# A change to a kernel

A Trainium2 kernel in raw Bass. Each change is traced through the code before it is run; then its result is given, and at the end why.

## The inputs

The reference program's inputs, by name, type and shape:

~~~text
x: float32 [4, 256, 512]
ctx_4096: float32 [4, 1601, 512]
L0_xattn_Wq: float32 [512, 512]
L0_xattn_Wk: float32 [512, 128]
L0_xattn_Wv: float32 [512, 128]
L0_xattn_Wo: float32 [512, 512]
L0_ffn_gate_w: float32 [16, 512]
L0_ffn_u: float32 [896, 512]
L0_ffn_g: float32 [896, 512]
L0_ffn_d: float32 [512, 896]
~~~

## The kernel

This version passes the check below. Parts that the changes do not touch are left out, as marked.

~~~python
from contextlib import ExitStack
import concourse.bass as bass
from concourse import mybir
F32 = mybir.dt.float32
F32R = mybir.dt.float32r
U32 = mybir.dt.uint32
ACT = mybir.ActivationFunctionType
ALU = mybir.AluOpType
AX = mybir.AxisListType
P = 128
B, S, D = 4, 256, 512
SK = 1601
C = D // P
# ... lines 14 to 16 left out
TILES = (SK + P - 1) // P
LAST = SK - (TILES - 1) * P
GROUPS = B * KV
# ... lines 20 to 25 left out
E, INTER = 16, 56
# ... lines 27 to 33 left out
KB = 1024
# ... lines 35 to 37 left out
AT_TURNED = 41 * KB
# ... lines 39 to 43 left out
AT_WT = AT_XN + 32 * KB
AT_GATE = 181 * KB
AT_WO_PARTS = 185 * KB
AT_GATE_RAW = 201 * KB
AT_EXPAND = 204 * KB
class Plan:
    pass
class Programs:
    def __init__(self, sync, gpsimd, tensor, scalar, vector):
        self.sync, self.gpsimd, self.tensor, self.scalar, self.vector = sync, gpsimd, tensor, scalar, vector
def k_base(nc):
    return (nc.sbuf_base + 63) // 64 * 64
def product(pe, out, lhsT, rhs, chunks, first=True, last=True, between=None):
    steps = [(p, q, c) for p, q in PARTS for c in chunks]
    for i, (p, q, c) in enumerate(steps):
        mm = pe.matmul(out, lhsT(p, c), rhs(q, c), start=first and i == 0,
                       stop=last and i == len(steps) - 1)
        if between and (i + 1) % len(chunks) == 0:
            between()
    return mm
def project(nc, k):
    base = [k_base(nc) + AT_EARLY_END]
    def sb(name, shape, dt):
        size = 4
        for n in shape[1:]:
            size *= n
        t = nc.alloc_sbuf_tensor_at(name, shape, dt, offset=base[0])
        base[0] += (size + 63) // 64 * 64
        return t
    def sem(name):
        return k.sem(name)
    wraw = sb("wraw", [P, C, D + 2 * P], F32)
    w = [sb(f"w{n}", [P, C, D + 2 * P], F32R) for n in ("hi", "lo")]
    tok = [sb(f"tok{i}", [P, 4, D], F32) for i in range(2)]
    tokT = [[k.at(f"tokT{n}{i}", [P, C, 4 * P], AT_TURNED + 8 * KB * (2 * i + j), F32R)
             for j, n in enumerate(("hi", "lo"))] for i in range(2)]
    out = [[sb(f"out{n}{i}", [P, 4 * P], F32R) for n in ("hi", "lo")] for i in range(2)]
    vT = k.at("vT", [P, 4 * P], AT_WO - 2 * KB)
    stats = sb("stats", [P, 8, 6], F32)
    mean_var = sb("mean_var", [P, 8, 2], F32)
    std = sb("std", [P, 8], F32)
    rstd = sb("rstd", [P, 8], F32)
    assert base[0] - k_base(nc) <= AT_EXPAND
    band = [k.at(f"band{i}", [2 * E, F], AT_TURNED + 32 * KB + 4 * KB * i) for i in range(2)]
    turn_bank = [k.bank[:, i, :] for i in range(3)]
    kq_bank = [k.bank[:, 4 + i, :] for i in range(2)]
    vt_bank, v_bank = k.bank[:, 6, :], k.bank[:, 7, :]
    w_loaded = [sem(f"w_loaded{i}") for i in range(3)]
    w_ready = sem("w_ready")
    w_hi_done = sem("w_hi_done")
    id_zero = sem("id_zero")
    id_ready = sem("id_ready")
    tok_loaded = [sem(f"tok_loaded{i}") for i in range(2)]
    stats_ready = sem("stats_ready")
    var_ready = sem("var_ready")
    eps_ready = sem("eps_ready")
    std_ready = sem("std_ready")
    rstd_ready = sem("rstd_ready")
    ln_done = sem("ln_done")
    turned = sem("turned")
    turn_hi = sem("turn_hi")
    turn_lo = sem("turn_lo")
    kq_ready = sem("kq_ready")
    kq_hi = sem("kq_hi")
    kq_lo = sem("kq_lo")
    stored = [sem(f"stored{i}") for i in range(2)]
    vt_ready = sem("vt_ready")
    vt_copied = sem("vt_copied")
    v_ready = sem("v_ready")
    v_free = sem("v_free")
    consts = sem("consts")
    x_tok = k.x.rearrange("b s d -> (b s) d")
    QU = 8
    X_TILES = B * S // P
    def tiles(r):
        return 4 if r < 3 else 1
    def rows(r):
        return P if r < 3 else LAST
    def bank_no(r, j):
        return (4 * r + j) % 3
# ... lines 124 to 142 stand in the diff
                sp.wait_ge(turned, first_tile(b, r - 2) + 4)
            src = k.ctx[bass.ds(b, 1), 512 * r:512 * r + P * (tiles(r) - 1) + rows(r), :]
# ... lines 145 to 169 stand in the diff
                if r < 3:
                    store_k(b - 1, r + 1)
            store_k(b, 0)
        with sp.Fori(1, B - 1) as b:
            batch(b)
        for i in range(2):
            sp.wait_ge(stored[i], 32 * (QU // 2 + 2))
        for i in range(2):
            k.load(sp, 0, i)
        batch(B - 1)
        for raw, w_dram in ((k.g_raw, k.g), (k.u_raw, k.u)):
            sp.dma_start(raw[:], w_dram.rearrange("(m p) d -> p m d", p=P)).then_inc(k.gu_loaded, 16)
        for r in range(1, 4):
            store_k(B - 1, r)
    def gpsimd(pool):
        nc.gpsimd.memset(k.ident[:], 0.0).then_inc(id_zero, 1)
# ... lines 186 to 192 stand in the diff
            nc.gpsimd.tensor_tensor(w[1][:, :, lo:hi], wraw[:, :, lo:hi], w[0][:, :, lo:hi].bitcast(F32),
                                    ALU.subtract).then_inc(w_ready, 1)
        pool.wait_ge(w_ready, 3)
        for i in range(2):
            k.fix_rows(pool, i)
        nc.gpsimd.memset(k.expand[:].bitcast(F32), 0.0).then_inc(consts, 1)
        nc.gpsimd.iota(k.expert_no[:], [[1, E]], base=0, channel_multiplier=0,
                       allow_small_or_imprecise_dtypes=True).then_inc(consts, 1)
        for i in range(2):
            nc.gpsimd.memset(band[i][:], 0.5).then_inc(consts, 1)
        pool.wait_ge(consts, 4)
        for i in range(2):
            nc.gpsimd.affine_select(out=band[i][:], in_=band[i][:], compare_op=ALU.is_ge, fill=0.0,
                                    base=INTER * E * i, pattern=[[1, F]], channel_multiplier=-INTER
                                    ).then_inc(consts, 1)
            pool.wait_ge(consts, 5 + 2 * i)
            nc.gpsimd.affine_select(out=band[i][:], in_=band[i][:], compare_op=ALU.is_ge, fill=0.0,
                                    base=INTER - 1 - INTER * E * i, pattern=[[-1, F]], channel_multiplier=INTER
                                    ).then_inc(consts, 1)
            pool.wait_ge(consts, 6 + 2 * i)
        nc.gpsimd.tensor_tensor(k.expand[0:2 * E, :], band[0][:], band[1][:], ALU.add).then_inc(consts, 1)
    def tensor(pe):
        early = iter(range(UNITS))
        def row():
            step = next(early, None)
            if step is not None:
# ... lines 219 to 231 stand in the diff
                                      tok[r % 2][0:np_, j, P * c:P * (c + 1)], k.ident[0:np_, 0:np_])
                mm.then_inc(turned, 1)
                if between and j % 2 == 1:
# ... lines 235 to 256 stand in the diff
            n, np_ = tiles(r), rows(r)
            pe.wait_ge(turn_lo, first_tile(b, r) + n)
            cols = P * (n - 1) + np_ + np_ % 2
            product(pe, vt_bank[:, 0:cols], lambda p, c: w[p][:, c, D + P:D + 2 * P],
# ... lines 261 to 267 stand in the diff
            pe.wait_ge(v_free, 4 * b + r + 1)
            for j in range(n):
# ... lines 270 to 282 stand in the diff
            unit(B - 1, r, following(B - 1, r) if r < 3 else None, row)
        for _ in range(UNITS):
            row()
    def scalar(act):
        act.sem_inc(v_free, 1)
        def turn_part(slot, j, t, np_, bank):
            act.wait_ge(turned, t + 1)
# ... lines 290 to 307 stand in the diff
                nc.scalar.activation(out[n % 2][0][:], kq_bank[n % 2], ACT.Copy).then_inc(kq_hi, 1)
        def unit(b, r, then):
            if then:
                turn_ctx(*then, FIRST_TILES)
            n, np_ = tiles(r), rows(r)
            cols = P * (n - 1) + np_
            act.wait_ge(vt_ready, 4 * b + r + 1)
# ... lines 315 to 338 stand in the diff
            unit(B - 1, r, following(B - 1, r) if r < 3 else None)
    def vector(dve):
        dve.sem_inc(k.rows_free, 3)
        def turn_part(slot, j, t, np_, bank):
            dve.wait_ge(turn_hi, t + 1)
            src = turn_bank[bank].rearrange("p (c n) -> p c n", c=C)[:, :, 0:np_]
            hi, lo = (tokT[slot][p][:, :, P * j:P * j + np_] for p in range(2))
            nc.vector.tensor_tensor(lo, src, hi.bitcast(F32), ALU.subtract).then_inc(turn_lo, 1)
        early = iter(range(UNITS))
        def row():
            step = next(early, None)
            if step is not None:
                k.rows_step_dve(dve, 0, 0, step)
        def turn_ctx(b, r, some, between=None):
            for j in some[:tiles(r)]:
                turn_part(r % 2, j, first_tile(b, r) + j, rows(r), bank_no(r, j))
                if between and j % 2 == 1:
                    between()
        def kq_part(n, slot, cols):
            dve.wait_ge(kq_hi, n + 1)
            nc.vector.tensor_tensor(out[slot][1][:, 0:cols], kq_bank[slot][:, 0:cols],
# ... lines 360 to 366 stand in the diff
                    turn_ctx(*then, some, between)
# ... lines 368 to 379 stand in the diff
            dve.wait_ge(std_ready, u + 1)
# ... lines 381 to 396 stand in the diff
            unit(B - 1, r, following(B - 1, r) if r < 3 else None, row)
        for _ in range(UNITS):
            row()
    k.consts, k.stored, k.v_free, k.kq_lo, k.v_done = consts, stored, v_free, kq_lo, v_ready
    k.all_stored, k.all_v, k.all_kq = 32 * (QU // 2 + 2 * B), 4 * B, QU + 4 * B
    return Programs(sync, gpsimd, tensor, scalar, vector)
def attend(nc, k):
    base = [k_base(nc) + AT_WORK]
    def sb(name, shape, dt):
        size = 4
        for n in shape[1:]:
            size *= n
        t = nc.alloc_sbuf_tensor_at(name, shape, dt, offset=base[0])
        base[0] += (size + 63) // 64 * 64
        return t
    def sem(name):
        return k.sem(name)
    ks, qs = [None] * FOUR, [None] * FOUR
    def operands(i):
        ks[i] = sb(f"ks{i}", [P, SK], F32R)
        qs[i] = sb(f"qs{i}", [P, QC], F32R)
    operands(0)
    piece_max = [sb(f"piece_max{i}", [P, UNITS], F32) for i in range(2)]
    neg_max = [sb(f"neg_max{i}", [P, NQ], F32) for i in range(2)]
    max_hi = [sb(f"max_hi{i}", [NQ, P], F32R) for i in range(2)]
    max_lo = [sb(f"max_lo{i}", [NQ, P], F32R) for i in range(2)]
    operands(1)
    assert base[0] - k_base(nc) <= AT_EARLY_END
    assert base[0] - k_base(nc) >= AT_RES
    operands(2)
    assert base[0] - k_base(nc) >= AT_XN
    operands(3)
    vg = [sb(f"vg{i}", [P, TILES, 2 * HD], F32) for i in range(2)]
    probs = [sb(f"probs{i}", [P, QC], F32) for i in range(FOUR)]
    pv = [sb(f"pv{i}", [P, S], F32) for i in range(2)]
    sums = sb("sums", [P, FOUR * QC // P], F32)
    inv_sums = sb("inv_sums", [P, FOUR * QC // P], F32)
    inv = sb("inv", [P, 2, S], F32)
    att = sb("att", [P, 2, S], F32)
    tick = sb("tick", [P, 1], F32)
    assert base[0] - k_base(nc) <= AT_GATE
    d_raw = k.at("d_raw", [P, C, F], AT_WO_PARTS)
    gate_raw = k.at("gate_raw", [E, D], AT_GATE_RAW)
    early_bank = [k.bank[:, i, :] for i in (3, 0, 1, 2)]
    score_bank = [k.bank[:, 2 * i:2 * i + 2, :].rearrange("p b n -> p (b n)") for i in range(2)]
    pv_bank = k.bank[:, 4, 0:S]
    row_bank = [k.bank[:, 5 + i, :] for i in range(3)]
    fixed_rows = sem("fixed_rows")
    loaded = [sem(f"qk_loaded{i}") for i in range(FOUR)]
    max_loaded = [sem(f"max_loaded{i}") for i in range(FOUR)]
    rows_ready = sem("rows_ready")
    rows_free = sem("rows_free")
    max_ready = sem("max_ready")
    max_split = sem("max_split")
    scores_ready = sem("scores_ready")
    probs_ready = sem("probs_ready")
    v_ready = sem("vg_ready")
    pv_done = sem("pv_done")
    pv_free = sem("pv_free")
    pv_moved = [sem(f"pv_moved{i}") for i in range(2)]
    sums_loaded = sem("sums_loaded")
    inv_ready = sem("inv_ready")
    inv_stored = sem("inv_stored")
    inv_loaded = sem("inv_loaded")
    att_ready, att_hi, att_lo = sem("att_ready"), sem("att_hi"), sem("att_lo")
    d_loaded, gate_loaded, wo_loaded = sem("d_loaded"), sem("gate_loaded"), sem("wo_loaded")
    turned = sem("w_turned")
    copied = [sem(f"w_copied{i}") for i in range(2)]
    gate_lo = sem("gate_lo")
    wo_hi, wo_lo = sem("wo_hi"), sem("wo_lo")
    w_hi, w_lo = sem("w_hi"), sem("w_lo")
    TURNS = GROUPS // FOUR
    MOVES = 16 * (REP + 1)
    FIXED = 3 * FOUR + 4
    AHEAD = TILES + 6
    ONE_BANK = 22
    PER_TURN = FOUR * (UNITS + 1)
    def keys(t):
        return P if t < TILES - 1 else LAST
    def units(part):
        return range(UNITS * part // TILES, UNITS * (part + 1) // TILES)
    def row_steps(g, i, t, last):
        ahead, part = divmod(t + AHEAD - TILES, TILES)
        g, i = g + 1 + ahead, i + 1 + ahead
        steps = []
        for u in units(part):
# ... lines 483 to 487 left out
    def index(g, step, last=False):
        if step == "max":
            return (UNITS + 1) * (g + 1) + (2 if not last else -1)
        if isinstance(g, int) and g == 0:
            return step
        return (UNITS + 1) * g - 1 + step + (step >= 3)
    def bank_of(g, step):
        if isinstance(g, int) and g == 0 and step != "max":
            return early_bank[0 if step < ONE_BANK else 1 + (step - ONE_BANK) % 3]
        return row_bank[index(0 if step == "max" or (isinstance(g, int) and g == 0) else 3, step) % 3]
    def first_rows(do):
        for part in range(AHEAD - TILES):
            for u in units(part):
# ... lines 501 to 504 left out
    def raw_blocks(n):
        m = n % FC
        if n < 2 * FC:
            return [(k.g_raw, k.u_raw)[n // FC][:, m, P * c:P * (c + 1)] for c in range(C)]
        if n < 3 * FC:
            return [d_raw[:, c, P * m:P * (m + 1)] for c in range(C)]
        return [gate_raw[:, P * c:P * (c + 1)] for c in range(C)]
    def turned_home(n):
# ... lines 513 to 515 left out
        if n < 3 * FC:
            return k.dT_full[:, m, :].rearrange("p (c n) -> p c n", c=C)
# ... lines 518 to 520 left out
    def turned_bank(n):
        return k.bank[:, n % 4, 0:C * width(n)]
    def turn_slots(last):
        return [divmod(s, TILES) for s in range(1, FOUR * TILES + (0 if last else 1))]
    def stage1_done(engine):
        engine.wait_ge(k.v_done, k.all_v)
        engine.wait_ge(k.v_free, k.all_v + 1)
        engine.wait_ge(k.kq_lo, k.all_kq)
        for i in range(2):
            engine.wait_ge(k.stored[i], k.all_stored)
# ... lines 531 to 535 left out
    def gpsimd(pool):
# ... lines 537 to 544 left out
        def copy(h, i):
            for rows, t0, t1 in ((P, 0, TILES - 1), (LAST, TILES - 1, TILES)):
                src = k.v[0:rows, bass.ds(h + i // FOUR, 1), t0:t1, HD * (i % FOUR):HD * (i % FOUR + 1)]
                nc.gpsimd.tensor_copy(vg[i % 2][0:rows, t0:t1, 0:HD],
# ... lines 549 to 573 left out
        def copy_next(h, i):
            pool.wait_ge(pv_done, TILES * (FOUR * h + i + 1))
# ... lines 576 to 578 left out
        with pool.Fori(1, TURNS - 1) as h:
# ... lines 580 to 587 left out
    def load(sp, h, i):
        g = FOUR * h + i
        for part in range(2):
            sp.dma_start(ks[i][2 * HD * part:2 * HD * (part + 1), :].bitcast(F32),
                         k.k_dram[part, bass.ds(HD * g, HD), :].partition_broadcast(2)
                         ).then_inc(loaded[i], 16)
            src = k.q_dram[part, bass.ds(REP * HD * g, REP * HD), :].rearrange("(h d) q -> d h q", h=REP)
            for row in (HD * part, HD * (part + 2)):
                sp.dma_start(qs[i][row:row + HD, :].bitcast(F32).rearrange("d (h q) -> d h q", h=REP),
                             src).then_inc(loaded[i], 16)
    def sync(sp):
        def put_max(g, i, last=False):
            sp.wait_ge(rows_free, index(g, "max", last) + 1 + 3)
            for n, src in enumerate((max_hi, max_lo)):
# ... lines 602 to 636 left out
        def group(h, i, first):
            put_max(FOUR * h + i + 1, i + 1)
            sp.wait_ge(scores_ready, TILES * (FOUR * h + i + 1))
# ... lines 640 to 646 left out
        with sp.Fori(1, TURNS - 1) as h:
# ... lines 648 to 650 left out
        for i in range(FOUR):
# ... lines 652 to 655 left out
            if i == FOUR - 1:
                sp.wait_ge(scores_ready, TILES * (GROUPS - 1) + 1)
# ... lines 658 to 662 left out
    def rows_step_pe(pe, g, i, step, last=False):
# ... lines 664 to 666 left out
        if isinstance(g, int) and g == 0 and step != "max" and step < ONE_BANK:
# ... lines 668 to 670 left out
        if step == "max":
            pe.transpose(bank[0:NQ, 0:P], neg_max[i % 2][:], k.ident[:]).then_inc(rows_ready, 1)
            return
        if isinstance(g, int) and g < 2 and step == 0:
# ... lines 675 to 681 left out
    def tensor(pe):
        def rows_step(g, i, step, last=False):
            rows_step_pe(pe, g, i, step, last)
        def scores(h, i, t):
            if t == 0:
                pe.wait_ge(max_loaded[i % FOUR], 32 * (h + i // FOUR + 1))
            s = TILES * i + t
            for half in range(2):
                mm = pe.matmul(score_bank[s % 2][0:keys(t), 512 * half:512 * (half + 1)],
                               ks[i % FOUR][0:SROWS, P * t:P * t + keys(t)],
                               qs[i % FOUR][0:SROWS, 512 * half:512 * (half + 1)], start=True, stop=True)
            mm.then_inc(scores_ready, 1)
        def p_v(h, i, t):
            g, s = FOUR * h + i, TILES * i + t
            pe.wait_ge(probs_ready, TILES * g + t + 1)
# ... lines 697 to 699 left out
            for j in range(REP):
                mm = pe.matmul(pv_bank[32 * j:32 * (j + 1), :], vg[i % 2][0:keys(t), t, :],
                               probs[s % FOUR][0:keys(t), S * j:S * (j + 1)],
                               start=t == 0, stop=t == TILES - 1)
            mm.then_inc(pv_done, 1)
        def slot(h, i, t, last):
# ... lines 706 to 708 left out
            p_v(h, *divmod(TILES * i + t - 1, TILES))
        def turn_weights(n):
# ... lines 711 to 716 left out
            for c, blk in enumerate(raw_blocks(n)):
                mm = pe.transpose(turned_bank(n)[:, w * c:w * (c + 1)], blk, k.ident[0:w, 0:w])
            mm.then_inc(turned, 1)
# ... lines 720 to 725 left out
        pe.wait_ge(k.kq_lo, k.all_kq)
# ... lines 727 to 738 left out
        with pe.Fori(0, TURNS - 1) as h:
# ... lines 740 to 743 left out
        p_v(TURNS - 1, FOUR - 1, TILES - 1)
    def scalar(act):
# ... lines 746 to 749 left out
        for n in range(0, W_UNITS, 2):
            act.wait_ge(turned, n + 1)
            nc.scalar.activation(turned_home(n), turned_bank(n).rearrange("p (c n) -> p c n", c=C), ACT.Copy
                                 ).then_inc(copied[0], 1)
        def exponential(h, i, t):
            s = TILES * i + t
            act.wait_ge(scores_ready, TILES * FOUR * h + s + 1)
            nc.scalar.activation(probs[s % FOUR][0:keys(t), :], score_bank[s % 2][0:keys(t), :], ACT.Exp,
                                 scale=HD ** -0.5).then_inc(probs_ready, 1)
        def take_pv(h, i):
            g = FOUR * h + i
            act.wait_ge(pv_done, TILES * (g + 1))
# ... lines 762 to 764 left out
        with act.Fori(0, TURNS - 1) as h:
# ... lines 766 to 792 left out
    def vector(dve):
# ... lines 794 to 796 left out
        def copy_weights(n):
            src = turned_bank(n).rearrange("p (c n) -> p c n", c=C)
            if n % 2:
                dve.wait_ge(turned, n + 1)
# ... lines 801 to 814 left out
        nc.vector.tensor_tensor(k.gateT[1][:, :, 0:E], turned_bank(n).rearrange("p (c n) -> p c n", c=C),
# ... lines 816 to 820 left out
        with dve.Fori(0, TURNS - 1) as h:
# ... lines 822 to 831 left out
        dve.wait_ge(scores_ready, TILES * (GROUPS - 2))
        dve.wait_ge(v_ready, 2 * GROUPS)
        for i, (w, parts) in enumerate(((k.gT_full, k.gT), (k.uT_full, k.uT), (k.dT_full, k.dT))):
# ... lines 835 to 845 left out
def mix(nc, k):
# ... lines 847 to 849 left out
    NT = B * T
# ... lines 851 to 858 left out
    xn = [tiny(f"xn{t}", [P, D]) for t in range(2)]
    stats, mean_var = tiny("stats3", [P, NT, 6]), tiny("mean_var3", [P, NT, 2])
# ... lines 861 to 869 left out
    ltT = k.at("ltT", [E, B * S], AT_ATT)
    wo_bank = [k.bank[:, i, :] for i in range(T)]
    turn_bank = [k.bank[:, 2 + i, :] for i in range(2)]
# ... lines 873 to 877 left out
    stats_ready = sem("stats3_ready")
# ... lines 879 to 882 left out
    turned = sem("xn_turned")
    turn_hi, turn_lo = sem("xn_hi"), sem("xn_lo")
# ... lines 885 to 895 left out
    def tensor(pe):
        def project_out(t):
# ... lines 898 to 902 left out
            product(pe, wo_bank[t % 2], lambda p, c: k.att[p][:, C * b + c, col:col + P],
                    lambda p, c: k.wo_part[p][:, c, :], range(C)).then_inc(wo_ready, 1)
        def turn(t):
            pe.wait_ge(xn_ready, t + 1)
            if t >= 2:
                pe.wait_ge(turn_lo, t - 1)
            for c in range(C):
                mm = pe.transpose(turn_bank[t % 2][:, P * c:P * (c + 1)], xn[t % 2][:, P * c:P * (c + 1)],
                                  k.ident[:])
            mm.then_inc(turned, 1)
        def logits_of(b):
            pe.wait_ge(turn_lo, T * (b + 1))
# ... lines 915 to 919 left out
            product(pe, lt_bank[b % 2], lambda p, c: k.gateT[p][:, c, :],
                    lambda p, c: k.xnT[p][:, c, S * b:S * (b + 1)], range(C)).then_inc(lt_ready, 1)
# ... lines 922 to 930 left out
        logits_of(B - 1)
        for b in range(B):
            pe.wait_ge(lt_copied, b + 1)
            for t in range(T * b, T * (b + 1)):
                mm = pe.transpose(logit_bank[:, E * t:E * (t + 1)], ltT[:, P * t:P * (t + 1)], k.ident[0:E, 0:E])
        mm.then_inc(logit_turned, 1)
# ... lines 937 to 940 left out
        for t in range(NT):
            mm = pe.transpose(wt_bank[0:2 * E, P * t:P * (t + 1)], wparts[:, t, :], k.ident[:])
        mm.then_inc(wt_turned, 1)
    def scalar(act):
        def std_of(t):
            act.wait_ge(var_ready, t + 1)
            nc.scalar.activation(std[:, t:t + 1], mean_var[:, t, 1:2], ACT.Sqrt, bias=k.eps[:]).then_inc(std_ready, 1)
        std_of(0)
        for t in range(NT):
            if t + 1 < NT:
                std_of(t + 1)
            act.wait_ge(turned, t + 1)
            nc.scalar.activation(k.xnT[0][:, :, P * t:P * (t + 1)],
                                 turn_bank[t % 2].rearrange("p (c n) -> p c n", c=C), ACT.Copy
# ... lines 955 to 960 left out
        b = B - 1
# ... lines 962 to 970 left out
    def vector(dve):
# ... lines 972 to 975 left out
        def add(t):
# ... lines 977 to 980 left out
            V.bn_stats(stats[:, t, :], res).then_inc(stats_ready, 1)
            dve.wait_ge(stats_ready, t + 1)
            V.bn_aggr(mean_var[:, t, :], stats[:, t, :]).then_inc(var_ready, 1)
        def normalise(t):
            dve.wait_ge(std_ready, t + 1)
            V.reciprocal(rstd[:, t:t + 1], std[:, t:t + 1]).then_inc(rstd_ready, 1)
            dve.wait_ge(rstd_ready, t + 1)
            if t >= 2:
                dve.wait_ge(turned, t - 1)
            V.tensor_scalar(xn[t % 2][:], k.res[:, t, :], mean_var[:, t, 0:1], rstd[:, t:t + 1], ALU.subtract,
                            ALU.mult).then_inc(xn_ready, 1)
        def split(t):
# ... lines 993 to 996 left out
            hi, lo = (k.xnT[p][:, :, P * t:P * (t + 1)] for p in range(2))
            V.tensor_tensor(lo, turn_bank[t % 2].rearrange("p (c n) -> p c n", c=C), hi.bitcast(F32),
                            ALU.subtract).then_inc(turn_lo, 1)
        add(0)
        add(1)
        normalise(0)
        k.invert_last(dve)
        for t in range(NT):
            if t + 1 < NT:
                normalise(t + 1)
# ... lines 1007 to 1041 left out
        for dst, n in ((w1, 0), (w2, 1)):
            mark(V.tensor_tensor(dst[:], numbers, over(at_f[:, :, n:n + 1]), ALU.is_equal))
        marked()
        for dst, n in ((w1, 0), (w2, 1)):
            mark(V.tensor_tensor(dst[:], dst[:], over(share[:, :, n:n + 1]), ALU.mult))
# ... lines 1047 to 1054 left out
def experts(nc, k):
# ... lines 1056 to 1058 left out
    h = [k.at(f"h_{n}", [P, FC, S], AT_ATT + 7 * KB * i, F32R) for i, n in enumerate(("hi", "lo"))]
# ... lines 1060 to 1078 left out
    stored = sem("y_stored")
    def turn_slots():
        return [divmod(s, FC) for s in range(2, FC + 2)]
    def sync(sp):
        y = k.y.rearrange("b (t p) d -> p b t d", p=P)
        with sp.Fori(0, B) as b:
            sp.wait_ge(y_ready, T * (b + 1))
            sp.dma_start(y[:, bass.ds(b, 1)].rearrange("p o t d -> p (o t) d"),
                         k.res[:, bass.ds(T * b, T), :]).then_inc(stored, 16)
        sp.wait_ge(stored, 16 * B)
    def gate_up(pe, b, m):
        for i, w in enumerate((k.gT, k.uT)):
            product(pe, gu_bank[BANK[m]][:, S * i:S * (i + 1)], lambda p, c: w[p][:, c, P * m:P * (m + 1)],
                    lambda p, c: k.xnT[p][:, c, bass.ds(S * b, S)], range(C))
    def tensor(pe):
        def first(b, m):
            n = FC * b + m
            if not isinstance(n, int) or n >= 2:
# ... lines 1097 to 1100 left out
        def second(b, m):
# ... lines 1102 to 1104 left out
            for t in range(T):
                mm = product(pe, down_bank[t], lambda p, c: h[p][:, c, P * t:P * (t + 1)],
                             lambda p, c: k.dT[p][:, c, :], [m], first=m == 0, last=m == FC - 1)
            if m == FC - 1:
                mm.then_inc(down_ready, 1)
# ... lines 1110 to 1113 left out
        with pe.Fori(0, B - 1) as b:
# ... lines 1115 to 1117 left out
        for i, m in turn_slots():
            if i == 0:
                first(B - 1, m)
            second(B - 1, FC * i + m - 2)
    def scalar(act):
# ... lines 1123 to 1132 left out
        with act.Fori(0, B - 1) as b:
# ... lines 1134 to 1136 left out
        for m in range(2, FC):
            gate(B - 1, m)
            hi_part(B - 1, m - 1)
        hi_part(B - 1, FC - 1)
    def vector(dve):
# ... lines 1142 to 1166 left out
        with dve.Fori(0, B - 1) as b:
# ... lines 1168 to 1171 left out
        for m in range(2, FC):
            gate(B - 1, m)
            lo_part(B - 1, m - 1)
        lo_part(B - 1, FC - 1)
        output(B - 1)
    k.gate_up = gate_up
    return Programs(sync, None, tensor, scalar, vector)
def build(nc, x, ctx_4096, wq, wk, wv, wo, gate_w, u, g, d, y):
    with ExitStack() as ctx:
        k = Plan()
        k.x, k.ctx, k.wq, k.wk, k.wv, k.wo, k.gate_w, k.u, k.g, k.d, k.y = x, ctx_4096, wq, wk, wv, wo, gate_w, u, g, d, y
# ... lines 1183 to 1188 left out
        k.ident = at("ident", [P, P], AT_IDENT)
        k.eps = at("eps", [P, 1], AT_EPS)
        k.expert_no = at("expert_no", [P, E], AT_NUMBERS)
        k.g_raw, k.u_raw = (at(f"{n}_raw", [P, FC, D], AT_ATT + 14 * KB * i) for i, n in enumerate(("g", "u")))
        k.att = [at(f"att_{n}", [P, B * C, S], AT_ATT + 16 * KB * i, F32R) for i, n in enumerate(("hi", "lo"))]
        k.wo_raw = at("wo_raw", [P, C, D], AT_WO)
        k.wo_part = [at(f"wo_{n}", [P, C, D], AT_WO_PARTS + 8 * KB * i, F32R) for i, n in enumerate(("hi", "lo"))]
        shapes = [P, C, F], [P, C, F], [P, FC, D]
        k.gT_full, k.uT_full, k.dT_full = (at(f"{n}T_full", shape, AT_TURNED + 14 * KB * i)
                                           for i, (n, shape) in enumerate(zip("gud", shapes)))
        k.gT, k.uT, k.dT = ([at(f"{n}T_{p}", shape, start + 14 * KB * i, F32R)
                             for p, start in (("hi", AT_V), ("lo", AT_TURNED))]
                            for i, (n, shape) in enumerate(zip("gud", shapes)))
        k.gateT = [at(f"gateT_{n}", [P, C, P], AT_GATE + 2 * KB * i, F32R) for i, n in enumerate(("hi", "lo"))]
        k.expand = at("expand", [P, F], AT_EXPAND, F32R)
        k.res = at("res", [P, B * S // P, D], AT_RES)
        k.xnT = [at(f"xnT_{n}", [P, C, B * S], AT_XN + 16 * KB * i, F32R) for i, n in enumerate(("hi", "lo"))]
        k.wT = at("wT", [P, B * S], AT_WT, F32R)
        k.v = at("v", [P, 2 * B, TILES, REP * HD], AT_V)
        k.k_dram = nc.dram_tensor("k_parts", [2, GROUPS * HD, SK], F32, kind="Internal").ap()
        k.q_dram = nc.dram_tensor("q_parts", [2, B * D, S], F32, kind="Internal").ap()
# ... lines 1210 to 1240 left out
_OUTS = [((B, S, D), 'float32')]
def kernel(**inputs):
# ... lines 1243 to 1252 left out
    for i, (shape, dtype) in enumerate(_OUTS):
# ... lines 1254 to 1259 left out
~~~

## The check

Each version is built for the chip and then run in the instruction-level simulator with its race detector on. The run must end, and the outputs must be finite and agree with the reference within bounds. A version can fail by a data race, a semaphore race, a deadlock, NaN or inf, wrong values, a read of memory that it has not written, or a refusal by the build. The simulator fills memory that was never written with NaN and refuses most reads of bytes that still belong to an earlier tile. The race detector takes semaphore waits and drains, with what follows from them, as order. Queue order serves between TensorE's matmuls and transposes, except in the row-tile case below; on another engine it does not order a compute instruction's write after an earlier compute instruction's read, whatever the distance. It also counts as data races, when nothing orders them, two engines on one PSUM bank and 32-partition quadrant, reads included; two matmuls from different row tiles of one tiling mode into one bank and quadrant; and two Pool instructions in which different Q7 cores both read or both write the same 16 partitions, the cores being counted from each operand's start partition. A wait on an engine's compute instruction covers its earlier compute instructions. Most reads of SBUF or PSUM bytes last written under another tensor's name are refused, padding included.

## Change 1, to the kernel above

~~~diff
--- before.py
+++ after.py
@@ -124,19 +124,26 @@
     FIRST_TILES, LAST_TILE = range(3), range(3, 4)
     def following(b, r):
         return b + (r + 1) // 4, (r + 1) % 4
+    def is_first(b, r):
+        return isinstance(b, int) and (b, r) == (0, 0)
     def first_tile(b, r):
-        return X_TILES + TILES * b + 4 * r
+        return 0 if is_first(b, r) else X_TILES + TILES * b + 4 * r
+    def product_no(b, r):
+        return 0 if is_first(b, r) else QU + 4 * b + r
+    def x_tile(u, j):
+        return 4 * (u + 1) + j
+    def q_no(u, m):
+        return 1 + 4 * u + m
     def sync(sp):
-        for u in range(2):
-            sp.dma_start(tok[u][:], x_tok[512 * u:512 * u + 512, :].rearrange("(t p) d -> p t d", p=P)
-                         ).then_inc(tok_loaded[u], 16)
-            if u == 0:
-                sp.dma_start(wraw[:, :, 0:D], k.wq.rearrange("(c p) n -> p c n", p=P)).then_inc(w_loaded[0], 16)
-        sp.dma_start(wraw[:, :, D:D + P], k.wk.rearrange("(c p) n -> p c n", p=P)).then_inc(w_loaded[1], 16)
-        sp.dma_start(wraw[:, :, D + P:], k.wv.rearrange("(c p) n -> p c n", p=P)).then_inc(w_loaded[2], 16)
+        def load_x(u):
+            if u == 1:
+                sp.wait_ge(turned, 4)
+            sp.dma_start(tok[1 - u][:], x_tok[512 * u:512 * u + 512, :].rearrange("(t p) d -> p t d", p=P)
+                         ).then_inc(tok_loaded[1 - u], 16)
         def load(b, r):
             if isinstance(b, int) and b == 0 and r < 2:
-                sp.wait_ge(turned, 4 * (r + 1))
+                if r == 1:
+                    sp.wait_ge(turned, x_tile(1, 0))
             elif r < 2:
                 sp.wait_ge(turned, first_tile(b - 1, r + 2) + tiles(r + 2))
             else:
@@ -145,25 +152,33 @@
             sp.dma_start(tok[r % 2][0:rows(r), 0:tiles(r), :],
                          src.rearrange("o (t p) d -> p (o t) d", p=rows(r))).then_inc(tok_loaded[r % 2], 16)
         def store_k(b, r):
-            sp.wait_ge(kq_lo, QU + 4 * b + r + 1)
+            sp.wait_ge(kq_lo, product_no(b, r) + 1)
             n = P * (tiles(r) - 1) + rows(r)
             for part in range(2):
                 sp.dma_start(k.k_dram[part, bass.ds(P * b, P), 512 * r:512 * r + n],
                              out[r % 2][part][:, 0:n].bitcast(F32)).then_inc(stored[r % 2], 16)
         def store_q(u):
             for m in range(C):
-                sp.wait_ge(kq_lo, 4 * u + m + 1)
+                n = q_no(u, m)
+                sp.wait_ge(kq_lo, n + 1)
                 for part in range(2):
                     dst = k.q_dram[part, 2 * D * u:2 * D * (u + 1), :].rearrange("(b n) q -> n b q", b=2)
-                    sp.dma_start(dst[P * m:P * (m + 1)], out[m % 2][part][:].bitcast(F32)
-                                 .rearrange("p (b q) -> p b q", b=2)).then_inc(stored[m % 2], 16)
+                    sp.dma_start(dst[P * m:P * (m + 1)], out[n % 2][part][:].bitcast(F32)
+                                 .rearrange("p (b q) -> p b q", b=2)).then_inc(stored[n % 2], 16)
+        def load_weights(i, w_dram, lo, hi):
+            sp.dma_start(wraw[:, :, lo:hi], w_dram.rearrange("(c p) n -> p c n", p=P)).then_inc(w_loaded[i], 16)
         load(0, 0)
+        load_weights(0, k.wv, D + P, D + 2 * P)
+        load_weights(1, k.wk, D, D + P)
+        load_x(0)
+        load_weights(2, k.wq, 0, D)
+        load_x(1)
+        store_k(0, 0)
         load(0, 1)
         store_q(0)
         load(0, 2)
         store_q(1)
         load(0, 3)
-        store_k(0, 0)
         def batch(b):
             for r in range(4):
                 load(b, r)
@@ -186,7 +201,7 @@
         pool.wait_ge(id_zero, 1)
         nc.gpsimd.affine_select(out=k.ident[:], in_=k.ident[:], compare_op=ALU.not_equal, fill=1.0, base=0,
                                 pattern=[[-1, P]], channel_multiplier=1).then_inc(id_ready, 1)
-        for i, (lo, hi) in enumerate(((0, D), (D, D + P), (D + P, D + 2 * P))):
+        for i, (lo, hi) in enumerate(((D + P, D + 2 * P), (D, D + P), (0, D))):
             pool.wait_ge(w_loaded[i], 16)
             nc.gpsimd.tensor_copy(w[0][:, :, lo:hi], wraw[:, :, lo:hi]).then_inc(w_hi_done, 1)
             pool.wait_ge(w_hi_done, i + 1)
@@ -219,13 +234,13 @@
                 k.rows_step_pe(pe, 0, 0, step)
         def turn_ctx(b, r, some, between=None):
             if some[0] == 0:
-                pe.wait_ge(tok_loaded[r % 2], 16 * (2 + 2 * b + r // 2))
-                if r == 0:
-                    pe.wait_ge(turn_lo, first_tile(b, 0))
+                pe.wait_ge(tok_loaded[r % 2], 16 if is_first(b, r) else 16 * (2 + 2 * b + r // 2))
+                if r == 0 and not is_first(b, r) or isinstance(b, int) and (b, r) == (0, 1):
+                    pe.wait_ge(turn_lo, first_tile(b, r))
             np_ = rows(r)
             for j in some[:tiles(r)]:
                 t = first_tile(b, r) + j
-                if j > 0 or r > 0:
+                if not isinstance(t, int) or t > 2:
                     pe.wait_ge(turn_lo, t - 2)
                 for c in range(C):
                     mm = pe.transpose(turn_bank[bank_no(r, j)][:, P * c:P * c + np_],
@@ -235,22 +250,22 @@
                     between()
         def turn_x(u):
             for j in range(4):
-                t = 4 * u + j
-                pe.wait_ge(ln_done, t + 1)
-                if t >= 3:
-                    pe.wait_ge(turn_lo, t - 2)
+                t = x_tile(u, j)
+                pe.wait_ge(ln_done, 4 * u + j + 1)
+                pe.wait_ge(turn_lo, t - 2)
                 for c in range(C):
-                    mm = pe.transpose(turn_bank[t % 3][:, P * c:P * (c + 1)], tok[u][:, j, P * c:P * (c + 1)], k.ident[:])
+                    mm = pe.transpose(turn_bank[t % 3][:, P * c:P * (c + 1)], tok[1 - u][:, j, P * c:P * (c + 1)],
+                                      k.ident[:])
                 mm.then_inc(turned, 1)
         def q_of(u):
-            pe.wait_ge(turn_lo, 4 * (u + 1))
-            pe.wait_ge(w_ready, 1)
+            pe.wait_ge(turn_lo, x_tile(u + 1, 0))
+            pe.wait_ge(w_ready, 3)
             for m in range(C):
-                n = 4 * u + m
+                n = q_no(u, m)
                 if n >= 2:
                     pe.wait_ge(kq_lo, n - 1)
                 product(pe, kq_bank[n % 2], lambda p, c: w[p][:, c, P * m:P * (m + 1)],
-                        lambda p, c: tokT[u][p][:, c, :], range(C)).then_inc(kq_ready, 1)
+                        lambda p, c: tokT[1 - u][p][:, c, :], range(C)).then_inc(kq_ready, 1)
         def unit(b, r, then, between=None):
             if then:
                 turn_ctx(*then, FIRST_TILES, between)
@@ -261,7 +276,8 @@
                     lambda p, c: tokT[r % 2][p][:, c, 0:cols], range(C), between=between).then_inc(vt_ready, 1)
             if then and then[1] < 3:
                 turn_ctx(*then, LAST_TILE, between)
-            pe.wait_ge(kq_lo, QU + 4 * b + r - 1)
+            if not is_first(b, r):
+                pe.wait_ge(kq_lo, product_no(b, r) - 1)
             product(pe, kq_bank[r % 2][:, 0:cols], lambda p, c: w[p][:, c, D:D + P],
                     lambda p, c: tokT[r % 2][p][:, c, 0:cols], range(C), between=between).then_inc(kq_ready, 1)
             pe.wait_ge(vt_copied, 4 * b + r + 1)
@@ -270,13 +286,17 @@
                 mm = pe.transpose(v_bank[0:np_, P * j:P * (j + 1)], vT[:, P * j:P * j + np_], k.ident[:])
             mm.then_inc(v_ready, 1)
         pe.wait_ge(id_ready, 1)
+        turn_ctx(0, 0, range(4))
+        pe.wait_ge(w_ready, 2)
+        unit(0, 0, None)
         turn_x(0)
+        q_of(0)
         turn_x(1)
-        q_of(0)
-        turn_ctx(0, 0, range(4))
+        turn_ctx(0, 1, range(4))
         q_of(1)
-        pe.wait_ge(w_ready, 3)
-        with pe.Fori(0, B - 1) as b:
+        for r in range(1, 4):
+            unit(0, r, following(0, r))
+        with pe.Fori(1, B - 1) as b:
             for r in range(4):
                 unit(b, r, following(b, r))
         for r in range(4):
@@ -290,18 +310,20 @@
             src = turn_bank[bank].rearrange("p (c n) -> p c n", c=C)[:, :, 0:np_]
             nc.scalar.activation(tokT[slot][0][:, :, P * j:P * j + np_], src, ACT.Copy).then_inc(turn_hi, 1)
         def turn_x(u):
+            if u == 1:
+                act.wait_ge(kq_ready, 1)
             for j in range(4):
-                turn_part(u, j, 4 * u + j, P, (4 * u + j) % 3)
+                turn_part(1 - u, j, x_tile(u, j), P, x_tile(u, j) % 3)
         def turn_ctx(b, r, some):
-            if isinstance(b, int) and b == 0 and r == 0:
-                act.wait_ge(kq_ready, 4)
-            elif some[0] == 0:
+            if isinstance(b, int) and (b, r) == (0, 1):
+                act.wait_ge(kq_ready, q_no(1, 0))
+            elif some[0] == 0 and not is_first(b, r):
                 act.wait_ge(kq_ready, QU + 4 * b + r - 1)
             for j in some[:tiles(r)]:
                 turn_part(r % 2, j, first_tile(b, r) + j, rows(r), bank_no(r, j))
         def q_of(u):
             for m in range(C):
-                n = 4 * u + m
+                n = q_no(u, m)
                 act.wait_ge(kq_ready, n + 1)
                 if n >= 2:
                     act.wait_ge(stored[n % 2], 32 * (n // 2))
@@ -315,24 +337,31 @@
             nc.scalar.activation(vT[:, 0:cols], vt_bank[:, 0:cols], ACT.Copy).then_inc(vt_copied, 1)
             if then and then[1] < 3:
                 turn_ctx(*then, LAST_TILE)
-            act.wait_ge(kq_ready, QU + 4 * b + r + 1)
-            act.wait_ge(stored[r % 2], 32 * (QU // 2 + 2 * b + r // 2))
+            act.wait_ge(kq_ready, product_no(b, r) + 1)
+            if not is_first(b, r):
+                act.wait_ge(stored[r % 2], 32 * (QU // 2 + 2 * b + r // 2))
             nc.scalar.activation(out[r % 2][0][:, 0:cols], kq_bank[r % 2][:, 0:cols], ACT.Copy).then_inc(kq_hi, 1)
             act.wait_ge(v_ready, 4 * b + r + 1)
             dst = k.v[0:np_, bass.ds(2 * b, 2), 4 * r:4 * r + n, :].rearrange("p h t d -> p t h d")
             src = v_bank[0:np_, 0:P * n].rearrange("p (t h d) -> p t h d", t=n, h=2)
             nc.scalar.activation(dst, src, ACT.Copy).then_inc(v_free, 1)
-        act.wait_ge(eps_ready, 1)
-        for u in range(2):
+        def std_of(u):
             act.wait_ge(var_ready, 4 * (u + 1))
             nc.scalar.activation(std[:, 4 * u:4 * u + 4], mean_var[:, 4 * u:4 * u + 4, 1], ACT.Sqrt,
                                  bias=k.eps[:]).then_inc(std_ready, 1)
+        act.wait_ge(eps_ready, 1)
+        turn_ctx(0, 0, range(4))
+        std_of(0)
+        unit(0, 0, None)
         turn_x(0)
+        std_of(1)
+        q_of(0)
         turn_x(1)
-        q_of(0)
-        turn_ctx(0, 0, range(4))
+        turn_ctx(0, 1, range(4))
         q_of(1)
-        with act.Fori(0, B - 1) as b:
+        for r in range(1, 4):
+            unit(0, r, following(0, r))
+        with act.Fori(1, B - 1) as b:
             for r in range(4):
                 unit(b, r, following(b, r))
         for r in range(4):
@@ -360,7 +389,7 @@
                                     out[slot][0][:, 0:cols].bitcast(F32), ALU.subtract).then_inc(kq_lo, 1)
         def q_of(u):
             for m in range(C):
-                kq_part(4 * u + m, m % 2, 4 * P)
+                kq_part(q_no(u, m), q_no(u, m) % 2, 4 * P)
         def unit(b, r, then, between=None):
             for some in (FIRST_TILES, LAST_TILE):
                 if then and (some[0] == 0 or then[1] < 3):
@@ -368,12 +397,13 @@
                 if between:
                     for _ in PARTS:
                         between()
-            kq_part(QU + 4 * b + r, r % 2, P * (tiles(r) - 1) + rows(r))
+            kq_part(product_no(b, r), r % 2, P * (tiles(r) - 1) + rows(r))
         nc.vector.memset(k.eps[:], EPS).then_inc(eps_ready, 1)
-        for u in range(2):
-            dve.wait_ge(tok_loaded[u], 16)
+        def normalise(u):
+            x = tok[1 - u]
+            dve.wait_ge(tok_loaded[1 - u], 16 * (u + 1))
             for j in range(4):
-                nc.vector.bn_stats(stats[:, 4 * u + j, :], tok[u][:, j, :]).then_inc(stats_ready, 1)
+                nc.vector.bn_stats(stats[:, 4 * u + j, :], x[:, j, :]).then_inc(stats_ready, 1)
             dve.wait_ge(stats_ready, 4 * (u + 1))
             for j in range(4):
                 nc.vector.bn_aggr(mean_var[:, 4 * u + j, :], stats[:, 4 * u + j, :]).then_inc(var_ready, 1)
@@ -381,16 +411,24 @@
             nc.vector.reciprocal(rstd[:, 4 * u:4 * u + 4], std[:, 4 * u:4 * u + 4]).then_inc(rstd_ready, 1)
             dve.wait_ge(rstd_ready, u + 1)
             for j in range(4):
-                nc.vector.tensor_scalar(tok[u][:, j, :], tok[u][:, j, :], mean_var[:, 4 * u + j, 0:1],
+                nc.vector.tensor_scalar(x[:, j, :], x[:, j, :], mean_var[:, 4 * u + j, 0:1],
                                         rstd[:, 4 * u + j:4 * u + j + 1], ALU.subtract, ALU.mult
                                         ).then_inc(ln_done, 1)
-        for u in range(2):
+        def turn_x(u):
             for j in range(4):
-                turn_part(u, j, 4 * u + j, P, (4 * u + j) % 3)
+                turn_part(1 - u, j, x_tile(u, j), P, x_tile(u, j) % 3)
+        turn_ctx(0, 0, range(4))
+        normalise(0)
+        unit(0, 0, None)
+        turn_x(0)
+        normalise(1)
         q_of(0)
-        turn_ctx(0, 0, range(4))
+        turn_x(1)
+        turn_ctx(0, 1, range(4))
         q_of(1)
-        with dve.Fori(0, B - 1) as b:
+        for r in range(1, 4):
+            unit(0, r, following(0, r))
+        with dve.Fori(1, B - 1) as b:
             for r in range(4):
                 unit(b, r, following(b, r))
         for r in range(4):
~~~

### Trace

1. Hunks in order.
- Helpers: `is_first`, `first_tile`, `product_no`, `x_tile`, `q_no` renumber `turned`/`turn_*` and `kq_*`.
- sync: loads become ctx(0,0), V and K weights, x0, Q weights, x1, then ctx(0,1), (0,2), (0,3). x(u) now lives in `tok[1-u]`. `store_k(0,0)` moves forward, and `out` and `stored` follow the parity of n.
- gpsimd: the weight split runs V, K, Q.
- tensor: turns ctx(0,0), runs unit(0,0), then x0, q0, x1, ctx(0,1), q1, units (0,1..3), and a loop from 1.
- scalar and vector: same order, with `std_of` and `normalise` split per half.

2. Numbers. X_TILES = 8, TILES = 13, QU = 8. Turned tiles: ctx(0,0) 0-3, x0 4-7, x1 8-11, ctx(0,1) 12-15, (0,2) 16-19, (0,3) 20, (1,0) from 8+13 = 21. Products: k(0,0) is 0, q0 1-4, q1 5-8, k(0,1) 9, (0,2) 10, (0,3) 11, (1,0) 12. Both sequences are gapless, and `all_kq` = 8+16 = 24 still counts them all.

3. Do the turn banks collide? Tiles 0-11 use t%3. PE waits `turn_lo, t - 2` for every t>2, so tile 3 (bank 0) waits 1 and tile 4 (bank 1) waits 2. Tile 12 goes to bank (4+0)%3 = 1, out of step with tile 11 in bank 2, but the condition `(b, r) == (0, 1)` adds `turn_lo` ≥ 12. Tile 15 (bank 1) waits 13, covering tile 12. Tile 16 (bank 2) waits 14, covering 13. Tile 20 (bank 0) waits 18, covering 17. Tile 21 waits 21. Banks are safe.

4. Do the product banks and `out` hold? Parity: 0 → bank 0, 1 → bank 1, ..., 8 → bank 0, 9 → r=1 bank 1, 10 → bank 0. PE for n=2 waits `kq_lo` ≥ 1; for n=9 it waits 8, so product 7 has been read. ScalarE for n=2 waits `stored[0]` ≥ 32, set by `store_k(0,0)`. For n=9 it waits 32*4 = 128 on `stored[1]` (n = 1, 3, 5, 7), and for n=10 160 on `stored[0]` (0, 2, 4, 6, 8). The counts agree, and each pair of stores finishes before the next on that semaphore can start.

5. Is `tokT` overwritten while in use? x0 writes the fresh slot 1. x1 writes slot 0 after `act.wait_ge(kq_ready, 1)`; product 0 follows the V product on PE, so both reads are over. ctx(0,1) writes slot 1 after `q_no(1,0)` = 5, meaning products 0-4. ctx(0,2) writes slot 0 after 8+2-1 = 9, meaning products 0-8. The lo half follows `turn_hi`. These close.

6. Weights. Pool gives `w_ready` 1 for V, 2 for K, 3 for Q. PE waits 2 before unit(0,0) and 3 in `q_of`. Each is right for its columns.

7. Is there a cycle? DVE: eps memset, turn ctx(0,0), normalise(0), unit(0,0), x0, normalise(1), q0. ACT: turn ctx(0,0), std_of(0), unit(0,0), x0, std_of(1), q0. `std_of(0)` needs only the stats of x0, whose load has no wait. `load_x(1)` needs `turned` 4, from tiles 0-3. `store_k(0,0)` needs product 0, after normalise(0). `load(0,1)` needs `turned` 8, the x0 tiles. Nothing waits on itself.

8. `tok_loaded` counts. Slot 0: ctx(0,0) 16, x1 32, ctx(0,2) 48, ctx(1,0) 64. Slot 1: x0 16, ctx(0,1) 32, ctx(0,3) 48. `normalise(1)` waits 32 on slot 0, PE for (0,2) waits 16*(2+1) = 48, and for (1,0) 64. The consumers' counts are right.

9. Now the writers of `tok`, against the last read of each slot.
- x1 over ctx(0,0) in slot 0: `sp.wait_ge(turned, 4)`, tiles 0-3. Good.
- ctx(0,1) over x0 in slot 1: `turned` ≥ 8. Good.
- ctx(0,2) over x1 in slot 0: r=2 takes the else branch, `sp.wait_ge(turned, first_tile(b, r - 2) + 4)`. Here `first_tile(0, 0)` is the changed helper and returns 0, so the wait is for 4. Before the change it returned 8 and the wait was for 12. The x1 tiles in `tok[0]` are 8-11, whose reads end only at `turned` 12.
- ctx(0,3) over ctx(0,1): 12+4 = 16. Good. ctx(1,0) over (0,2): 16+4 = 20. Good.

10. Does something else on the SP queue order ctx(0,2) after tile 11? Earlier SP waits are `turned` 4 and 8, `kq_lo` 1, and in `store_q(0)` `kq_lo` up to q_no(0,3)+1 = 5. `kq_lo` 5 means DVE finished q0, which covers normalise(1), so the in-place DVE writes to `tok[0]` are ordered. PE's order is `q_of(0)`, then `turn_x(1)`. Reaching `kq_lo` 5 proves only that product 4 is done; the transposes of tiles 8-11 come after it on PE. Tile 11 even waits `turn_lo` ≥ 9, which DVE gives in its `turn_x(1)`, after its `q_of(0)` has posted `kq_lo` 5. So SP can issue the write of `tok[0][:, 0:4, :]` with tile 11 still untransposed, and no wait joins the DMA to `pe.transpose(..., tok[1 - u][:, j, ...])` with u=1. The store DMAs issued before it do not help: SP does not wait for them, and the Trainium skill, in its page on DMA, says that one DMA is not held behind another on the same queue.

11. Is a semaphore race or wrong count met earlier? The 48 on `tok_loaded[0]` comes after 32 was consumed by DVE, so its own increments are clean. Symbolic b in the loops starts at 1, and `is_first` is false for it. `store_k(b - 1, r + 1)` always has r+1 ≥ 1, so product_no does not need the special case there.

12. Where k.v lies relative to the early buffers is in left-out constants, and nothing rests on it. The printed lines show one fault: ctx(0,2) is loaded over x1 in `tok[0]` with `turned` ≥ 4 in place of 12. It is unordered on every schedule, whether or not the late tile's values are actually spoiled. The values could also be wrong, but the race detector should report the DMA write against the TensorE reads first. The forecast is a data race in SBUF.

Verdict before the run: it fails with a data race (chance of passing: 3 in 100).

### Result

The version failed with a data race.

~~~text
RaceCondition: Single-core race (core 0)
WRITE(tok0_79) without proper synchronization with prior op READ(tok0_79) which is PE instruction #109, but this WRITE is only synchronized with PE instructions through #108. The current op is SDMA packets on HWDGE queue of SP (qSPDynamicHW) engines 0,1,2,3,4,5,6,7,8,9,10,11,12,13,14,15 (#17 on engine 0).
Prior Instruction I-1196 :  PE Matmult wait:S[turn_lo]>=6 out=[dt.float32@psum_set+1024:[[4096, 128], [1, 128]]] in=[dt.float32@ident_49_set:[[128, 128], [1, 128]], dt.float32@tok0_79_set:[[2048, 128], [1, 128]]] start_tensor_calc=True stop_tensor_calc=True is_transpose=True tile_size=(128, 128) tile_position=(0, 0) 
Current Instruction I-188 :  SP DMACopy wait:S[turned]>=4 out=[dt.float32@tok0_79_set:[[2048, 128], [512, 4], [1, 512]]] in=[dt.float32@in_ctx_4096_dram_set+524288:[[512, 128], [65536, 4], [1, 512]]] queue=qSPDynamicHW mode=Copy oob_is_err=True cce_op=AluOpType.bypass single_packet=False ant_dge_precooked=True  update:S[tok_loaded0]+=16
~~~

## Trying a fix

Step 9 names it: `turned`>=4 is the wait of `load(0, 2)`, whose source offset 524288 is row 1024, and PE #109's `turn_lo`>=6 marks tile 8, the first x1 tile in `tok[0]`. The repair can supply a wait for `turned` 12. `first_tile(0, 0)` must stay 0 for its other users.

~~~diff
--- before.py
+++ after.py
@@ -148,5 +148,5 @@
                 sp.wait_ge(turned, first_tile(b - 1, r + 2) + tiles(r + 2))
             else:
-                sp.wait_ge(turned, first_tile(b, r - 2) + 4)
+                sp.wait_ge(turned, x_tile(2, 0) if is_first(b, r - 2) else first_tile(b, r - 2) + 4)
             src = k.ctx[bass.ds(b, 1), 512 * r:512 * r + P * (tiles(r) - 1) + rows(r), :]
             sp.dma_start(tok[r % 2][0:rows(r), 0:tiles(r), :],
~~~

`x_tile(2, 0)` is 12, so the DMA follows the transposes of tiles 8-11, and through them the DVE writes and reads of x1. The new risk is a cycle, but those tiles need only loads and stores that SP issues before this wait. `load(0, 3)` and later batches keep their counts. What remains is a fault hidden behind this one, perhaps in left-out placement or in the earlier writes of `k.v`. Chance of passing: 88 in 100.

The patched version passed the check.

The pass confirms that `turned` 12 orders the load after the x1 transposes; the patched version was not run on a chip. The patch cures the fault: the DMA rewrites all four rows of tiles, so waiting for tile 11 is no more order than needed. It gives up only the unsafe early issue of that load.

## Why change 1 failed

The rule that decides the case is in the check: semaphore waits and drains, with what follows from them, count as order, so the DMA needs a wait that covers the slot's last reader. Before the change `first_tile(0, 0)` + 4 was 8 + 4 = 12; the change makes it 0 + 4 = 4, while the slot's last readers are still the transposes of tiles 8-11. On a chip the engines are joined only by semaphores, so raw context could replace x1 before its transpose. That damage was not run.

The trace in hindsight. Steps 9 and 10 decided it and hold: the first finds the lowered wait, and the second shows that no earlier SP wait makes up for it.

The pass with only this wait changed settles, for the checker, the doubts closed in steps 3 to 8: banks, `out` parity, `tokT` slots, weight order, cycles and counts. It likewise settles the placement of `k.v`, which step 12 left to left-out constants. The patched version showed no second fault.

To carry over. When a change alters a tile-numbering helper or puts other work between two users of a buffer, recompute each wait that guards a reuse of that buffer and check that it, or an order already in force, still covers the slot's last use.
